# A change to a kernel

A Trainium2 kernel in raw Bass. Each change is traced through the code before it is run; then its result is given, and at the end why.

## The inputs

From the reference program:

~~~python
kernel_name = 'mk_conv_attn_hybrid_d2_conv_nchw1024_r4_f72ebf'
~~~

The reference program's inputs, by name, type and shape:

~~~text
x: float32 [16, 256, 16, 16]
L0_conv_cheb: float32 [3, 256, 256]
L0_conv_Theta: float32 [3, 16, 16]
L0_conv_W1: float32 [16]
L0_conv_W2: float32 [16, 16]
L0_conv_W3: float32 [16]
L0_conv_b_s: float32 [1, 256, 256]
L0_conv_V_s: float32 [256, 256]
L0_conv_U1: float32 [256]
L0_conv_U2: float32 [16, 256]
L0_conv_U3: float32 [16]
L0_conv_b_e: float32 [1, 16, 16]
L0_conv_V_e: float32 [16, 16]
L0_conv_tw: float32 [16, 16, 1, 3]
L0_conv_tb: float32 [16]
L0_conv_rw: float32 [16, 16]
L0_conv_rb: float32 [16]
L0_conv_gamma: float32 [16]
L0_conv_beta: float32 [16]
L1_attn_Wq: float32 [256, 256]
L1_attn_Wk: float32 [256, 256]
L1_attn_Wv: float32 [256, 256]
L1_attn_Wo: float32 [256, 256]
L1_attn_bo: float32 [256]
L1_ffn_router_w: float32 [16, 256]
L1_ffn_correction_bias: float32 [16]
L1_ffn_gate_w: float32 [16, 256, 64]
L1_ffn_up_w: float32 [16, 256, 64]
L1_ffn_down_w: float32 [16, 64, 256]
L1_ffn_shared_gate_w: float32 [512, 256]
L1_ffn_shared_up_w: float32 [512, 256]
L1_ffn_shared_down_w: float32 [256, 512]
~~~

## The kernel

This version passes the check below. Parts that the changes do not touch are left out, as marked.

~~~python
import concourse.bass as bass
from concourse import mybir
from collections import namedtuple
from contextlib import ExitStack
F32 = mybir.dt.float32
F32R = mybir.dt.float32r
I32 = mybir.dt.int32
ALU = mybir.AluOpType
ACT = mybir.ActivationFunctionType
AX = mybir.AxisListType
P = 128
B = 16
N = 256
T = 16
L = 256
PAIRS = B // 2
HEADS = 16
EXPERTS = 16
HIDDEN = 64
SHARED = 512
FF = EXPERTS * HIDDEN + SHARED
CHUNKS = FF // P
ROUTED = EXPERTS * HIDDEN // P
STEPS = CHUNKS
HALF = STEPS // 2
NEWTON = 3
BIG = 3e30
ROWS_OF_PAIR = 8 * 16
UNCHOSEN = -1e30
FILLER = -2e30
Room = namedtuple("Room", "x_s xT xg th sT um eTx r2 l2 a_s y_s zsq sg xb ab te eT eq stats mv gmv gsq gvar grstd smax ssum rinv "
                  "emax esum msum vsum vrstd")
SMALL = {}
CONST = {}
def columns(table, parts):
    at = 0
    for name, width in parts:
        table[name] = (at, at + width)
        at += width
    return at
N_SMALL = columns(SMALL, [("sides", 128), ("weigh_sides", 256), ("w3", 1), ("w2", 16), ("w1", 1), ("ve", 16),
                          ("be", 16), ("tb", 16), ("rb", 16), ("gamma", 16), ("beta", 16), ("bo", 2),
                          ("router", 32), ("corr", 16)])
N_CONST = columns(CONST, [("ident", 128), ("mean8", 128), ("heads16", 128), ("causal", 128), ("even", 1), ("odd", 1),
                          ("heads", 64)])
class Signal:
    def __init__(self, sem, names, early=()):
        self.sem, self.names, self.early = sem, names, early
        self.turns = {}
    def of(self, pair):
        return self.early[pair] if pair < len(self.early) else self.sem
    def at(self, pair, name):
        before = pair - len(self.early) if pair >= len(self.early) else 0
        return before * len(self.names) + self.names.index(name) + 1
    def mark(self, pair, name):
        turn = self.turns.get(pair, 0)
        assert self.names[turn] == name, (name, self.names[turn])
        self.turns[pair] = turn + 1
        return self.of(pair), 1
CHAINS = {
    "conv": "gn xg xT0 xT1 M prod Epre Eexp Erep lr p2 sp0 sp1 rv0 rv1 st0 st1 Y0 Y1 o0 o1 tc0 tc1".split(),
    "tail": "xb z1 z2 z3".split(),
    "attn": ("tok0 tok1 nrm xl0 xl1 k0 k1 v0 v1 q0 q1 kt kv dent rd S00 V00 S01 V01 S10 at0 V10 S11 V11 at1 wo0 wo1 exp").split(),
    "route": "tk0 tk1 nrm2 xn0 xn1 lg r1 r2 r3 r4 cb silu".split(),
}
def ffn_steps():
    steps = []
    for j in range(STEPS):
        steps += [f"gu{j}", f"h{j}"]
        steps.append(f"dn{j - 1}" if j else "dn_last")
        if not j:
            steps.append("out1")
        if j == HALF:
            steps.append("out0")
        steps.append(f"w{j}")
    return steps
def all_steps():
    late = ("dn_last", "out1")
    steps = [(p - (n in late), n) for p in range(PAIRS) for n in ffn_steps()][0:]
    return [s for s in steps if s[0] >= 0] + [(PAIRS - 1, n) for n in late]
CHAINS["ffn"] = ffn_steps()
CHAINS["warm"] = [f"hot{i}" for i in range(24)]
CHAINS["high"] = [f"high{i}" for i in range(14)]
CHAINS["low"] = [f"low{i}" for i in range(14)]
ONCE = ("warm", "high", "low")
ROOMS = 3
FIRST = {"conv": "gn", "tail": "xb", "attn": "tok0", "route": "tk0"}
AHEAD = {"conv": 1, "tail": 1, "attn": 0, "route": 0}
TURNS = (2, PAIRS - 2)
OPENING = """
    0:gn 0:xg 0:hot0 0:xT0 1:gn 1:xg 0:M 0:xT1 1:xT0 0:high0 0:hot1 0:hot2 0:Y0 2:gn 1:M 1:xT1 0:hot3 0:prod 0:Epre 0:hot4
    0:Eexp 0:high1 0:hot5 1:Y0 1:prod 2:xg 1:Epre 0:Erep 0:lr 0:hot6 1:Eexp 0:high2 2:xT0 0:p2 1:Erep 2:M 1:lr 0:sp0
    0:low0 0:hot7 0:rv0 0:xb 1:p2 0:sp1 0:st0 0:hot8 0:rv1 0:hot9 0:Y1 0:hot10 0:st1 0:o0 2:xT1 1:sp0 0:o1 0:tc0 1:rv0
    1:sp1 1:st0 0:tc1 0:high3 2:Y0 0:hot11 0:z1 0:hot12 1:rv1 2:prod 0:z2 0:low1 1:Y1 0:hot13 1:st1 0:z3 1:o0 2:Epre 1:o1
    2:Eexp 0:tok0 0:tok1 1:tc0 1:tc1 0:nrm 1:xb 1:z1 2:Erep 0:xl0 0:xl1 1:z2 2:lr 0:hot14 0:k0 1:z3 0:k1 0:v1 0:q0 0:v0
    0:kt 0:q1 0:high4 2:p2 0:hot15 0:hot16 0:high5 0:dent 0:kv 0:rd 0:low2 0:high6 0:S00 0:hot17 0:high7 2:sp0 0:V00 0:S01
    0:hot18 0:high8 0:hot19 0:low3 0:low4 0:at0 0:high9 2:rv0 0:hot20 0:V01 0:S10 0:hot21 2:sp1 2:st0 0:V10 0:low5 0:S11
    2:rv1 0:low6 0:hot22 0:V11 0:high10 0:at1 2:Y1 0:high11 0:wo0 0:wo1 0:hot23 0:tk0 0:tk1 0:nrm2 2:st1 2:o0 0:xn0 0:xn1
    0:low7 1:tok0 1:tok1 0:low8 0:lg 0:r1 1:nrm 0:r2 0:low9 0:low10 +2 2:o1 +1 2:xb 0:r3 1:xl0 1:xl1 2:tc0 +1 0:low11
    0:high12 0:silu 0:low12 0:high13 0:r4 0:cb 1:k0 +1 1:k1 1:v1 1:q0 +1 1:v0 1:kt +3 1:q1 +2 2:tc1 +1 0:low13 1:dent +2
    1:kv +1 1:rd +2 1:S00 +4 0:exp 1:V00 +2 2:z1 1:S01 +2 1:at0 +2 1:V01 +1 1:S10 +3 1:V10 +1 1:S11 +1 1:V11 +1 2:z2 1:at1
    +2 2:z3 +1 1:wo0 1:wo1 +3 1:tk0 1:tk1 +4 1:nrm2 +2 1:xn0 1:xn1 1:exp +1
"""
BODY = """
    +1 tok0 lg +1 gn tok1 +3 nrm xg +2 r1 xl0 +1 xT0 xl1 M +2 xT1 r2 k0 k1 v1 q0 v0 r3 +2 Y0 silu +1 r4 cb prod Epre Eexp
    kt q1 +2 Erep dent kv +1 rd lr +2 S00 +1 V00 +1 p2 +4 S01 +2 sp0 rv0 sp1 +1 st0 +2 at0 rv1 +1 V01 +1 S10 +1 Y1 +1 V10
    st1 o0 o1 xb tc0 tc1 z1 +1 S11 +3 V11 +1 at1 z2 +1 wo0 wo1 +1 tk0 +3 tk1 +4 nrm2 z3 +1 xn0 xn1 +1 exp +1
"""
CLOSING = """
    +1 7:tok0 7:tok1 +2 7:nrm +3 6:lg +1 6:r1 +1 7:xl0 7:xl1 6:r2 +1 6:r3 6:silu +1 6:r4 6:cb +2 7:k0 7:k1 7:v1 7:q0 7:v0
    7:kt 7:q1 +3 7:dent 7:kv +2 7:rd +1 7:S00 +2 7:V00 7:S01 7:at0 +1 7:V01 +1 7:S10 +4 7:V10 7:S11 +1 7:V11 +1 7:at1 +1
    7:wo0 +2 7:wo1 7:tk0 7:tk1 +4 7:nrm2 +2 7:xn0 +6 7:xn1 +4 7:lg 7:r1 +4 7:r2 +2 7:r3 7:silu +2 7:r4 7:cb +3 +16 7:exp
    +29
"""
def chain_of(name):
    return next(c for c in CHAINS if name in CHAINS[c])
# ... lines 117 to 119 left out
    def put(pair, name):
        if name[0] == "+":
            n = int(name[1:])
            out.extend(steps[:n])
            del steps[:n]
        else:
            out.append((pair, name))
# ... lines 127 to 142 left out
PROGRAM = program()
ORDER = [n for q, n in PROGRAM if q == PAIRS // 2]
def in_order(chain, results):
    return [r for n in ORDER if n in CHAINS[chain] for r in results.get(n, "").split()]
def chunks_of(j):
    k = (j + ROUTED // 2) % HALF
    return [2 * k, 2 * k + 1]
def routed(j):
    return chunks_of(j)[0] < ROUTED
ROUTED_STEPS = [j for j in range(STEPS) if routed(j)]
GROUPS = [f"{b}{lc}" for b in range(2) for lc in range(2)]
NO_TILE = ["xg", "rd", "Eexp", "rv0", "rv1", "nrm", "nrm2", "at0", "at1", "exp", "silu"] + ["V" + g for g in GROUPS] + CHAINS["tail"] + CHAINS["ffn"] + [n for c in ONCE for n in CHAINS[c]] + "lg r1 r2 r3 r4 cb".split()
RING = 4
def banks_of(name):
    return [f"{name}_{j}" for j in range({"S": 4, "Y": 4, "p2": 2}.get(name if name == "p2" else "" if name == "rd" else name[0], 0))] or [name]
FILLS = [(p, t) for p, n in PROGRAM if n not in NO_TILE for t in banks_of(n)]
PLACE = {f: i for i, f in enumerate(FILLS)}
def graph_attention_moe(nc, x, out, small, consts, cheb, theta, tconv, vsT, bsT, wqkvT, woT, gateT, upT, down):
    x_v = x.rearrange("(p b) (c n) f t -> p b n c (f t)", b=2, n=P)
    out_v = out.rearrange("(p b) (c n) f t -> p b n c (f t)", b=2, n=P)
    with ExitStack() as ctx:
        def sb(name, shape, dt=F32):
            return ctx.enter_context(nc.sbuf_tensor(name, shape, dt))
        def sem(name):
            return ctx.enter_context(nc.semaphore(name))
        with ExitStack() as loading:
            raw = loading.enter_context(nc.sbuf_tensor("raw_weights", [P, 2 * 768 + 4 * FF + CHUNKS * N], F32))[:, :]
# ... lines 170 to 195 left out
        def small_at(name, rows=P):
            a, b = SMALL[name]
            return sm[0:rows, a:b]
        def const_at(name, rows=P):
            a, b = CONST[name]
            return cs[0:rows, a:b]
        ident = const_at("ident")
        def views(whole):
            place = [0]
            def part(*shape):
                width = 1
                for n in shape:
                    width *= n
                v = whole[:, place[0]:place[0] + width]
                place[0] += width
                names = "abcd"[:len(shape)]
                if len(shape) == 1:
                    return v
                return v.rearrange(f"p ({' '.join(names)}) -> p {' '.join(names)}", **dict(zip(names, shape)))
            return part
        def conv_room(first, filters, x_f, little, rows):
            part = views(first)
            xT = part(2, 2, N)
            xg = part(2, 2, N)
            sT = part(2, 2, N)
            sT_f = first[:, 2048:3072]
            a_f, y_f = filters[:, 0:1536], filters[:, 1536:3072]
            part = views(little)
            ab = part(4, 64)
            te, eT, eq = (part(2 * T)[0:T].rearrange("p (b s) -> p b s", b=2) for i in range(3))
            stats = part(4, 6)
            mv, gmv = part(4, 2), part(4, 2)
            gsq, gvar, grstd = part(4), part(4), part(4)
            smax, ssum, rinv = part(2, 2), part(2, 2), part(2, 2)
            emax, esum = part(2)[0:T], part(2)[0:T]
            part = views(rows)
            return Room(
                x_s=x_f.rearrange("p (b m l) -> p b m l", b=2, m=2), xT=xT, xg=xg, th=xg, sT=sT, um=sT_f[:, 512:768],
                eTx=sT_f[0:T, 0:512].rearrange("p (b j f) -> p b j f", b=2, j=T), r2=sT_f[:, 0:256], l2=sT_f[:, 512:768],
                a_s=a_f.rearrange("p (k m n) -> p k m n", k=3, m=2),
                y_s=[v.rearrange("p (m c k s) -> p m c k s", m=2, c=2, k=3) for v in (y_f, first[:, 1024:2560])],
                zsq=a_f[:, 0:1024].rearrange("p (b r) -> p b r", b=2), sg=y_f[:, 0:1024].rearrange("p (b c n) -> p b c n", b=2, c=2),
                xb=[y_f[:, 1024:1536], a_f[:, 1024:1536]], ab=ab, te=te, eT=eT, eq=eq,
                stats=stats, mv=mv, gmv=gmv, gsq=gsq, gvar=gvar, grstd=grstd, smax=smax, ssum=ssum, rinv=rinv, emax=emax, esum=esum,
                msum=part(2, 32), vsum=part(2, 32), vrstd=part(2, 32))
        shared = sb("shared", [P, 7680])
        part = views(shared)
        xt = part(2, 2, N)
        k_f = part(2, 512)
        q_f = part(2, 512)
        q_eo = part(2, 2, 512)
        kvm = part(512)
        p_s = part(4, 512)
        zs = p_s[:, 0:2]
        ktok = p_s[:, 2]
        rd_s = xt.rearrange("p b c n -> p b (c n)")
        attn = q_eo[:, 0]
        rooms = [conv_room(shared[:, 0:3072], shared[:, 3072:6144], shared[:, 6144:7168], shared[:, 7168:7680], shared[:, 2816:3008]),
                 conv_room(raw[:, 3072:6144], raw[:, 6144:9216], raw[:, 9216:10240], sl, hb),
                 conv_room(*(sb(n, [P, w])[:, :] for n, w in (("first", 3072), ("filters", 3072), ("x_s", 1024), ("conv_small", 424), ("row_sums", 192))))]
        def room(p):
            return rooms[min(p, ROOMS - 1)]
        tst = sb("tst", [P, 4, 6])
        tmv = sb("tmv", [P, 4, 2])
        tve = sb("tve", [P, 4])
        trs = sb("trs", [P, 4])
        shift = sb("shift", [P, 4])
        normed_h = [sb(f"normed_h{i}", [P, 2, 512], F32R) for i in range(2)]
        normed_l = [sb(f"normed_l{i}", [P, 2, 512], F32R) for i in range(2)]
        v_s = sb("v_s", [P, 2, 2, 8, 48])
        minus_half = sb("minus_half", [P, 4])
        sc = sb("sc", [P, 4, EXPERTS])
        scb = sb("scb", [P, 4, EXPERTS])
        pair_room = sb("pairs", [P, 96])
        pairs = pair_room[:, :].rearrange("p (g s) -> p g s", s=6)
        gs = sb("gs", [P, 4, 10])
        gtop = sb("gtop", [P, 4, 8])
        gtake = sb("gtake", [P, 4, 8])
        emark = sb("emark", [P, 4, 20])
        gmark = emark[:, :, 0:10]
        gneg = sb("gneg", [P, 4, 4])
        es = sb("es", [P, 4, 20])
        etop = gtop
        etake = sb("etake", [P, 4, 8])
        wsel = pair_room[:, 0:64].rearrange("p (q e) -> p q e", q=4)
        wsum = sb("wsum", [P, 4])
        turned = sb("turned_weights", [P, 4 * EXPERTS])
        dens_kept = nc.dram_tensor("denominators_by_head", (2, 32, 512), F32).ap()
        rows_kept = nc.dram_tensor("weights_by_expert", (2, EXPERTS, 512), F32).ap()
        hh = sb("hh", [P, 2, 512], F32R)
        hl = sb("hl", [P, 2, 512], F32R)
        bank = [ctx.enter_context(nc.psum_tensor(f"ring{i}", [P, 512], F32)) for i in range(RING)]
        num = ctx.enter_context(nc.psum_tensor("num", [P, 512], F32))
        g_ps = ctx.enter_context(nc.psum_tensor("g_ps", [P, 512], F32))
        u_ps = ctx.enter_context(nc.psum_tensor("u_ps", [P, 512], F32))
        d_ps = ctx.enter_context(nc.psum_tensor("d_ps", [P, 512], F32))
        def tile(p, name):
            return bank[PLACE[p, name] % RING]
        def x1_at(p):
            return kept[:, p % 3]
        def x2_at(p):
            return kept[:, p % 3].rearrange("p c b l -> p c (b l)")
        def rows_of(p, b):
            return kept[:, p % 3, :, b, :].rearrange("p m (o t) -> p m o t", t=T)
        def early(name):
            return [sem(f"{name}_of_pair{p}") for p in range(ROOMS - 1)]
        load = {n: sem("load_" + n) for n in ("first", "small", "rest", "graph", "blocks")}
        x_loaded = sem("x_loaded")
        early_x_loaded = early("x_loaded")
        piece_loaded = [sem(f"piece_loaded{i}") for i in range(14)]
        rows_written = sem("rows_written")
        dens_written = sem("denominators_written")
        dens_spread = sem("denominators_spread")
        over_loaded = [sem(f"over_loaded{i}") for i in range(2)]
        piece_high = sem("piece_high")
        piece_low = sem("piece_low")
        out_stored = [sem(f"out_stored{i}") for i in range(3)]
        prep_dve = sem("prep_dve")
        prep_act = sem("prep_act")
        prep_pool = sem("prep_pool")
        prep_pe = sem("prep_pe")
        BI = ["0", "1"]
        tiles = lambda chain: in_order(chain, {n: n for n in CHAINS[chain] if n not in NO_TILE})
        filled = {c: Signal(sem(f"{c}_tile_filled"), tiles(c), early("conv_tile_filled") if c == "conv" else ()) for c in ("conv", "attn", "route")}
        def filled_at(p, name):
            sig = filled[chain_of(name)]
            return sig.of(p), sig.at(p, name)
        def fill(p, name):
            return filled[chain_of(name)].mark(p, name)
        conv_dve = Signal(sem("conv_by_dve"), in_order("conv", {
            "gn": "bn0 bn1 bn2 bn3 ag0 ag1 ag2 ag3 msq m2 gm gsq gvar", "xg": "xg0 xg1 xg2 xg3",
            "M": "um sums left0 right1 left1", "prod": "te", "Epre": "emax esub", "Eexp": "e1 e2 e3 e4 e5 esum erec ET", "Erep": "EW WE", "p2": "pb0 pb1", "tc0": "res0", "tc1": "res1",
            "sp0": "smax0", "sp1": "smax1", "rv0": "rinv0", "rv1": "rinv1", "st0": "A00 A01 A02", "st1": "A10 A11 A12"}), early("conv_by_dve"))
        conv_act = Signal(sem("conv_by_act"), in_order("conv", {
            "xT0": "xT0", "xT1": "xT1", "Y0": "y00 r00 y01 r01 y02 r02 y03 r03", "Y1": "y10 r10 y11 r11 y12 r12 y13 r13", "prod": "thE", "Epre": "expE", "lr": "l2 r20 r21",
            "p2": "th0 th1", "sp0": "ex00 ex01", "sp1": "ex10 ex11", "rv0": "ns00 ns01", "rv1": "ns10 ns11",
            "o0": "sg0", "o1": "sg1", "tc0": "relu0", "tc1": "relu1"}), early("conv_by_act"))
        conv_pool = Signal(sem("conv_by_pool"), in_order("conv", {"gn": "rstd", "Y0": "rb0", "Y1": "rb1"}), early("conv_by_pool"))
        conv_pe = Signal(sem("conv_by_pe"), in_order("conv", {"o0": "o00 o01"}), early("conv_by_pe"))
        tail_dve = Signal(sem("tail_by_dve"), in_order("tail", {
            "z1": "sum0 sum1 sub0 sub1",
            "z2": "vs0 vs1 vv half guess " + " ".join(f"yy{i} yv{i} y{i}" for i in range(NEWTON)), "z3": "n10 n30"}), early("tail_by_dve"))
        tail_act = Signal(sem("tail_by_act"), ["sq0", "sq1"], early("tail_by_act"))
        tail_pool = Signal(sem("tail_by_pool"), in_order("tail", {"xb": "xb0 xb1", "z1": "zg0 zg1", "z3": "n11 n31"}), early("tail_by_pool"))
        norm_names = {"0": "bs0 bs1", "1": "bs2 bs3 ba0 ba1 ba2 ba3 ve"}
        attn_dve = Signal(sem("attn_by_dve"), in_order("attn", {
            "tok0": norm_names["0"], "tok1": norm_names["1"], "nrm": "shift", "xl0": "lo0", "xl1": "lo1", "k0": "kmin0 k0",
            "k1": "kmin1 k1 scan00 scan01 scan10 scan11", "q0": "qmin0 q0 zq0", "q1": "qmin1 q1 zq1", "kv": "kvm", "dent": "da dr",
            **{"S" + g: " ".join(banks_of("S" + g)) for g in GROUPS}, "at0": "at0", "at1": "at1", "wo0": "x20", "wo1": "x21"}))
        attn_act = Signal(sem("attn_by_act"), in_order("attn", {
            "nrm": "nm0 nm1 nm2 nm3", "xl0": "hi0", "xl1": "hi1", "k0": "ek0", "k1": "ek1", "v0": "ve0 vo0", "v1": "ve1 vo1",
            "q0": "eq0", "q1": "eq1 qe0 qo0 qe1 qo1", "kt": "kt"}))
        attn_pool = Signal(sem("attn_by_pool"), ["rstd"])
        choose = " ".join(["et"] + [f"er{q}" for q in range(4)])
        route_dve = Signal(sem("route_by_dve"), in_order("route", {
            "tk0": norm_names["0"], "tk1": norm_names["1"], "nrm2": "shift", "xn0": "lo0", "xn1": "lo1",
            "lg": "low logits", "r1": "one sig sb p1 p2 p3 gs", "r2": "gx0 gx1 gx2 gx3 gt gr0 gr1 gr2 gr3 gn es", "r3": "ex0 ex1 ex2 ex3 " + choose,
            "r4": "ws wsum weps wrec wn", "cb": "cb"}))
        route_act = Signal(sem("route_by_act"), in_order("route", {
            "nrm2": "nm0 nm1 nm2 nm3", "xn0": "hi0", "xn1": "hi1", "lg": "eneg"}))
# ... lines 356 to 367 left out
        READ_OUT = {"gn": [(conv_dve, "gm")], "M": [(conv_dve, "um")], "prod": [(conv_dve, "te")],
# ... lines 369 to 390 left out
        def wait_fill(eng, i):
            turn, name = FILLS[i]
            for signal, result in READ_OUT[name]:
                eng.wait_ge(signal.of(turn), signal.at(turn, result))
        def wait_bank(eng, p, name):
            if PLACE[p, name] >= RING:
                wait_fill(eng, PLACE[p, name] - RING)
        LAST_IN = [max(i for i in range(len(FILLS)) if i % RING == r) for r in range(RING)]
        def alone(p):
            return p == PAIRS - 1
        def gate_up(p, j):
            return ((g_ps, u_ps), bank[0:2], bank[2:4])[j % 3 if alone(p) else 0]
        def per_row(v):
            return v.rearrange("p (m o) -> p m o", m=2).unsqueeze(3).to_broadcast([P, 2, T, T])
        def carry(dve):
            dve.memset(carrier[:, 0:1], 0.0)
        def mm3(eng, ps, wh, wl, xh, xl, start, stop, **how):
            eng.matmul(ps, wh, xh, start=start, stop=False, **how)
            eng.matmul(ps, wh, xl, start=False, stop=False, **how)
            return eng.matmul(ps, wl, xh, start=False, stop=stop, **how)
        def run(body):
            eng, front, route, ffn = body
            for p, name in PROGRAM:
                if name in CHAINS["ffn"]:
                    kind = name.rstrip("0123456789")
                    ffn(p, kind, int(name[len(kind):]) if kind != "dn_last" else STEPS - 1)
                elif name in ("lg", "r1", "r2", "r3", "r4", "cb"):
                    route(p, name)
                else:
                    front(p, name)
        wide = 768
        PIECES = []
        for c in range(2):
            PIECES.append((wqkvT[c * P:(c + 1) * P, :], wqkv_h[:, c, :], wqkv_l[:, c, :], raw[:, wide * c:wide * (c + 1)]))
        def feed_forward(w, high, low, at, k, half):
            part = slice(half * wide, (half + 1) * wide)
            PIECES.append((w[k * P:(k + 1) * P, part], high[:, k, part], low[:, k, part], raw[:, at + k * FF + part.start:at + k * FF + part.stop]))
        for half in (1, 0):
            feed_forward(gateT, gate_h, gate_l, 2 * wide, 0, half)
        EARLY_PIECES = len(PIECES)
        for half in (1, 0):
            feed_forward(gateT, gate_h, gate_l, 2 * wide, 1, half)
            for k in range(2):
                feed_forward(upT, up_h, up_l, 6 * wide, k, half)
        for k in (2, 3, 0, 1):
            third = slice(3 * k, 3 * k + 3)
            PIECES.append((down[3 * k * P:(3 * k + 3) * P, :].rearrange("(c j) n -> j c n", j=P), down_h[:, third, :], down_l[:, third, :],
                           raw[:, wide * (10 + k):wide * (11 + k)].rearrange("p (c n) -> p c n", c=3)))
        ONE_PART = 3 + 5
        BOTH_PARTS = 3 + 8
        ROUTED_DOWN = {2: 13, 3: 14, 4: 14, 5: 14}
        PREP_POOL = 10
        assert len(PIECES) == len(CHAINS["high"]) == len(CHAINS["low"])
        block = ctx.enter_context(nc.Block())
        @block.sync
        def _(sp):
            for b in range(2):
                sp.dma_start(rooms[0].x_s[:, b], x_v[0, b]).then_inc(early_x_loaded[0], 16)
            sp.dma_start(cs[:, 0:256], consts[:, 0:256]).then_inc(load["first"], 16)
            sp.dma_start(sm[:, :], small).then_inc(load["small"], 16)
            sp.dma_start(cs[:, 256:], consts[:, 256:]).then_inc(load["rest"], 16)
            for b in range(2):
                sp.dma_start(rooms[1].x_s[:, b], x_v[1, b]).then_inc(early_x_loaded[1], 16)
            for b in range(2):
                sp.dma_start(rooms[2].x_s[:, b], x_v[2, b]).then_inc(x_loaded, 16)
            sp.dma_start(theta_s[:, :, :, :], theta).then_inc(load["blocks"], 16)
            sp.dma_start(tconv_s[:, :, :], tconv).then_inc(load["blocks"], 16)
            sp.dma_start(vs_s[:, :, :], vsT.rearrange("(c j) k -> j c k", j=P)).then_inc(load["graph"], 16)
            sp.dma_start(bs_s[:, :, :], bsT.rearrange("(c j) k -> j c k", j=P)).then_inc(load["graph"], 16)
            for k in range(3):
                sp.dma_start(cheb_s[:, k], cheb[k].rearrange("(c m) n -> m c n", m=P)).then_inc(load["graph"], 16)
            sp.dma_start(wo_s[:, :, :], woT.rearrange("(c j) k -> j c k", j=P)).then_inc(load["graph"], 16)
            for i in range(len(PIECES)):
                if i == EARLY_PIECES:
                    sp.wait_ge(tail_dve.of(1), tail_dve.at(1, "n30"))
                    sp.wait_ge(tail_pool.of(1), tail_pool.at(1, "n31"))
                sp.dma_start(PIECES[i][3], PIECES[i][0]).then_inc(piece_loaded[i], 16)
            def prefetch(p):
                sp.wait_ge(tail_pool.of(p - 1), tail_pool.at(p - 1, "xb1"))
                for b in range(2):
                    sp.dma_start(rooms[ROOMS - 1].x_s[:, b], x_v[p, b]).then_inc(x_loaded, 16)
            def store(p, b):
                done = second_half if b else ffn_dve
                sp.wait_ge(done.of(p), done.at(p, f"out{b}"))
                sp.dma_start(out_v[p, b], x1_at(p)[:, :, b, :]).then_inc(out_stored[p % 3], 16)
            def keep_rows(p):
                sp.wait_ge(route_dve.of(p), route_dve.at(p, "cb"))
                by_block = rows_kept[p % 2].rearrange("e (h q a t) -> a q e h t", h=2, q=2, a=4)
                for a in range(4):
                    for q in range(2):
                        first = 32 * a + EXPERTS * q
                        sp.dma_start(by_block[a, q], turned[first:first + EXPERTS, :].rearrange("e (h t) -> e h t", h=2)).then_inc(rows_written, 16)
                sp.wait_ge(rows_written, ROWS_OF_PAIR * (p + 1))
            def spread_denominators(p):
                sp.wait_ge(attn_dve.of(p), attn_dve.at(p, "dr"))
                by_head = dens_kept[p % 2]
                sp.dma_start(by_head.rearrange("h (q l) -> q h l", l=P), rdh).then_inc(dens_written, 16)
                sp.wait_ge(dens_written, 16 * (p + 1))
                for c in range(2):
                    sp.dma_start(rd_s[:, c, :], by_head[8 * c:8 * c + 8].unsqueeze(1).to_broadcast([8, 16, 512])).then_inc(dens_spread, 16)
            def spread_rows(p, r):
                j = ROUTED_STEPS[r]
                if p or r > 1:
                    user = (p, ROUTED_STEPS[r - 2]) if r > 1 else (p - 1, ROUTED_STEPS[r - 2])
                    sp.wait_ge(ffn_dve.of(user[0]), ffn_dve.at(user[0], f"w{user[1]}"))
                first = 2 * chunks_of(j)[0]
                toks = slice(j // HALF * L, (j // HALF + 1) * L)
                for e in range(2):
                    source = rows_kept[p % 2].rearrange("(c e) l -> e c l", e=2)[e, first // 2:first // 2 + 2, toks]
                    sp.dma_start(over[64 * e:64 * e + 64, r % 2].rearrange("p (c l) -> p c l", c=2),
                                 source.unsqueeze(0).to_broadcast([64, 2, L])).then_inc(over_loaded[r % 2], 16)
            for p, name in PROGRAM:
                if name == "xb" and ROOMS - 1 <= p < PAIRS - 1:
                    prefetch(p + 1)
                if name in ("out0", "out1"):
                    store(p, int(name[3]))
                if name == "rd":
                    spread_denominators(p)
                if name == "cb":
                    keep_rows(p)
                    spread_rows(p, 0)
                    spread_rows(p, 1)
                if name[0] == "w" and name[1:].isdigit() and int(name[1:]) in ROUTED_STEPS[:-2]:
                    spread_rows(p, ROUTED_STEPS.index(int(name[1:])) + 2)
            for i in range(3):
                sp.wait_ge(out_stored[i], 32 * len(range(i, PAIRS, 3)))
        @block.gpsimd
        def _(pool):
            pool.memset(minus_half[:, :], -0.5).then_inc(prep_pool, 1)
            pool.memset(carrier[:, 1:2], 0.0).then_inc(prep_pool, 1)
            for r in rooms:
                pool.memset(r.ab[:, :, :], 0.0).then_inc(prep_pool, 1)
            pool.memset(gs[:, :, :], FILLER).then_inc(prep_pool, 1)
            pool.memset(gtake[:, :, :], FILLER).then_inc(prep_pool, 1)
            pool.memset(es[:, :, :], FILLER).then_inc(prep_pool, 1)
            pool.memset(etake[:, :, :], FILLER).then_inc(prep_pool, 1)
            pool.memset(v_s[:, :, :, :, :], 0.0).then_inc(prep_pool, 1)
            pool.wait_ge(prep_pool, 1)
            def front(p, name):
                g = room(p)
                if name == "gn":
                    pool.wait_ge(conv_dve.of(p), conv_dve.at(p, "gvar"))
                    pool.tensor_tensor(g.grstd[:, :], g.gvar[:, :], minus_half[:, 0:4], ALU.pow).then_inc(*conv_pool.mark(p, "rstd"))
                if name in ("Y0", "Y1"):
                    b = int(name[1])
                    if p == 0 and not b:
                        pool.wait_ge(prep_dve, 6)
                    pool.wait_ge(conv_act.of(p), conv_act.at(p, f"r{b}3"))
                    res = x1_at(p)[:, :, b, :].rearrange("p m (c s) -> p m c s", s=2 * T)
                    pool.tensor_tensor(res, res, bias[:, :, :].rearrange("p t o -> p (t o)").unsqueeze(1).to_broadcast([P, 8, 2 * T]).unsqueeze(1).to_broadcast([P, 2, 8, 2 * T]),
                                       ALU.add).then_inc(*conv_pool.mark(p, f"rb{b}"))
                if name == "xb":
                    if p == 0:
                        pool.wait_ge(load["small"], 16)
                    pool.wait_ge(conv_dve.of(p), conv_dve.at(p, "xg3"))
                    beta = small_at("beta").unsqueeze(1).to_broadcast([P, 2, T]).unsqueeze(2).to_broadcast([P, 2, T, T])
                    for b in range(2):
                        pool.wait_ge(*filled_at(p, f"o{b}"))
                        pool.tensor_tensor(g.xb[b].rearrange("p (m f t) -> p m f t", m=2, t=T), g.x_s[:, b].rearrange("p m (f t) -> p m f t", t=T),
                                           beta, ALU.add).then_inc(*tail_pool.mark(p, f"xb{b}"))
                if name == "z1":
                    gm = small_at("gamma").unsqueeze(1).to_broadcast([P, 2, T]).unsqueeze(2).to_broadcast([P, 2, T, T])
                    for b in range(2):
                        pool.wait_ge(tail_dve.of(p), tail_dve.at(p, f"sub{b}"))
                        pool.wait_ge(tail_act.of(p), tail_act.at(p, f"sq{b}"))
# ... lines 556 to 569 left out
            def ffn(p, kind, j):
                if kind == "w":
                    pool.wait_ge(ffn_act.of(p), ffn_act.at(p, f"hi{j}"))
                    pool.tensor_tensor(hl[:, j % 2, :], hb, hh[:, j % 2, :].bitcast(F32), ALU.subtract).then_inc(*ffn_pool.mark(p, f"lo{j}"))
# ... lines 574 to 578 left out
            def split(i):
                act.wait_ge(piece_loaded[i], 16)
                act.activation(PIECES[i][1], PIECES[i][3], ACT.Copy).then_inc(piece_high, 1)
            def heads(ps, c):
                return ps.rearrange("p (lc j e) -> p (lc j) e", lc=2, e=32)[:, :, 16 * c:16 * c + 16]
# ... lines 584 to 678 left out
            def route(p, name):
                if name == "lg":
                    act.wait_ge(route_dve.of(p), route_dve.at(p, "logits"))
                    act.activation(sc[:, :, :], sc[:, :, :], ACT.Exp, scale=-1.0).then_inc(*route_act.mark(p, "eneg"))
            def ffn(p, kind, j):
                if kind == "h":
                    act.wait_ge(ffn_pe.of(p), ffn_pe.at(p, f"g{j}"))
                    if alone(p) and j:
                        act.wait_ge(ffn_dve.of(p), ffn_dve.at(p, f"h{j - 1}"))
                    act.activation(sl, gate_up(p, j)[0][:, :], ACT.Silu).then_inc(*ffn_act.mark(p, f"si{j}"))
                if kind == "w":
                    act.wait_ge(ffn_dve.of(p), ffn_dve.at(p, f"w{j}" if routed(j) else f"h{j}"))
                    act.activation(hh[:, j % 2, :], hb, ACT.Copy).then_inc(*ffn_act.mark(p, f"hi{j}"))
            run((act, front, route, ffn))
        @block.vector
        def _(dve):
            def prepare():
                dve.wait_ge(load["small"], 16)
                dve.wait_ge(load["first"], 16)
                dve.tensor_scalar(ve_h[:, :, :], small_at("ve", T).unsqueeze(1).to_broadcast([T, 4, T]), 0.5, None, ALU.mult).then_inc(prep_dve, 1)
                dve.tensor_copy(iw1[:, 0:16], const_at("ident", T)[:, 0:16]).then_inc(prep_dve, 1)
                dve.tensor_copy(iw1[:, 16:17], small_at("w1", T)).then_inc(prep_dve, 1)
                dve.tensor_copy(iw1[:, 17:18], small_at("w1", T)).then_inc(prep_dve, 1)
                dve.wait_ge(prep_act, 1)
                dve.tensor_tensor(router[:, :, 1, :], small_at("router").rearrange("p (k e) -> p k e", k=2), router[:, :, 0, :].bitcast(F32), ALU.subtract).then_inc(prep_dve, 1)
                dve.tensor_tensor(bias[:, :, :], small_at("tb").unsqueeze(1).to_broadcast([P, 2, T]), small_at("rb").unsqueeze(1).to_broadcast([P, 2, T]),
                                  ALU.add).then_inc(prep_dve, 1)
            def split(i):
                _, high, low, whole = PIECES[i]
                dve.wait_ge(piece_high, i + 1)
                dve.tensor_tensor(low, whole, high.bitcast(F32), ALU.subtract).then_inc(piece_low, 1)
            def layer_stats(p, sig, t, b):
                for lc in range(2):
                    q = 2 * b + lc
                    dve.bn_stats(tst[:, q, :], t[:, lc * N:(lc + 1) * N]).then_inc(*sig.mark(p, f"bs{q}"))
            def gather_stats(p, sig):
                dve.wait_ge(sig.of(p), sig.at(p, "bs3"))
                carry(dve)
                for q in range(4):
                    dve.bn_aggr(tmv[:, q, :], tst[:, q, :]).then_inc(*sig.mark(p, f"ba{q}"))
                dve.wait_ge(sig.of(p), sig.at(p, "ba3"))
                dve.tensor_scalar(tve[:, :], tmv[:, :, 1], 1e-5, None, ALU.add).then_inc(*sig.mark(p, "ve"))
            def norm_shift(p, sig, pool_sig):
                dve.wait_ge(pool_sig.of(p), pool_sig.at(p, "rstd"))
                dve.scalar_tensor_tensor(shift[:, :], tmv[:, :, 0], -1.0, trs[:, :], ALU.mult, ALU.mult).then_inc(*sig.mark(p, "shift"))
            def own(sig, p, name):
                dve.wait_ge(sig.of(p), sig.at(p, name))
# ... lines 726 to 884 left out
                    dve.wait_ge(attn_act.of(p), attn_act.at(p, "e" + name))
                    dve.tensor_scalar(f[:, c, :], f[:, c, :], 1.0, None, ALU.min).then_inc(*at.mark(p, f"{name[0]}min{c}"))
                    own(at, p, f"{name[0]}min{c}")
                    dve.scalar_tensor_tensor(f[:, c, :], t[:, :], 0.0, f[:, c, :], ALU.max, ALU.add).then_inc(*at.mark(p, name))
                if name == "k1":
                    for c in range(2):
                        own(at, p, f"k{c}")
                        for b in range(2):
                            k_b = k_f[:, c, b * L:(b + 1) * L]
                            dve.tensor_tensor_scan(zs[:, c, b * L:(b + 1) * L], k_b, k_b, 0.0, ALU.add, ALU.max).then_inc(*at.mark(p, f"scan{c}{b}"))
                if name in ("q0", "q1"):
                    c = int(name[1])
                    own(at, p, name)
                    dve.tensor_tensor(zs[:, c, :], zs[:, c, :], q_f[:, c, :], ALU.mult).then_inc(*at.mark(p, f"zq{c}"))
                if name == "kv":
                    dve.tensor_tensor(kvm[:, :].rearrange("p (q e) -> p q e", q=4), t[:, :].rearrange("p (q e) -> p q e", q=4),
                                      const_at("heads16").unsqueeze(1).to_broadcast([P, 4, P]), ALU.mult).then_inc(*at.mark(p, "kvm"))
                if name == "dent":
                    if p:
                        dve.wait_ge(dens_written, 16 * p)
                    dve.tensor_scalar(rdh, t[:, 0:P], 1e-5, None, ALU.add).then_inc(*at.mark(p, "da"))
                    own(at, p, "da")
                    dve.reciprocal(rdh, rdh).then_inc(*at.mark(p, "dr"))
                if name[0] == "S":
                    at_group = GROUPS.index(name[1:])
                    dve.wait_ge(*filled_at(p, name))
                    if not at_group:
                        dve.wait_ge(*filled_at(p, "dent"))
                        dve.wait_ge(*filled_at(p, "kv"))
                    if at_group:
                        dve.wait_ge(pv_done.of(p), pv_done.at(p, "V" + GROUPS[at_group - 1]))
                    for j, n in enumerate(banks_of(name)):
                        dve.tensor_tensor(p_s[:, j, :].rearrange("p (h l) -> p h l", h=4), tile(p, n)[:, :].rearrange("p (h l) -> p h l", h=4),
                                          const_at("causal").unsqueeze(1).to_broadcast([P, 4, P]), ALU.mult).then_inc(*at.mark(p, n))
                if name in ("at0", "at1"):
                    b = int(name[2])
                    dve.wait_ge(pv_done.of(p), pv_done.at(p, f"V{b}1"))
                    dve.wait_ge(dens_spread, 16 * 2 * (p + 1))
                    dve.tensor_tensor(attn[:, :, b * L:(b + 1) * L], num[:, :].rearrange("p (c l) -> p c l", c=2),
                                      rd_s[:, :, b * L:(b + 1) * L], ALU.mult).then_inc(*at.mark(p, f"at{b}"))
                if name in ("wo0", "wo1"):
                    c = int(name[2])
                    dve.scalar_tensor_tensor(x2_at(p)[:, c, :], t[:, :], small_at("bo")[:, c:c + 1], x2_at(p)[:, c, :],
                                             ALU.add, ALU.add).then_inc(*at.mark(p, f"x2{c}"))
                if name in ("tk0", "tk1"):
                    layer_stats(p, rt, t, int(name[2]))
                    if name == "tk1":
                        gather_stats(p, rt)
                if name == "nrm2":
                    norm_shift(p, rt, route_pool)
                if name in ("xn0", "xn1"):
                    c = int(name[2])
                    dve.wait_ge(route_act.of(p), route_act.at(p, f"hi{c}"))
                    dve.tensor_tensor(normed_l[p % 2][:, c, :], t[:, :], normed_h[p % 2][:, c, :].bitcast(F32), ALU.subtract).then_inc(*rt.mark(p, f"lo{c}"))
            def route(p, name):
                rt = route_dve
                if name == "lg":
                    dve.wait_ge(route_pe.of(p), route_pe.at(p, "lg"))
                    by_part = num[:, 0:128].rearrange("p (q s e) -> p q s e", q=4, s=2)
                    dve.tensor_copy(scb[:, :, :], by_part[:, :, 1, :]).then_inc(*rt.mark(p, "low"))
                    own(rt, p, "low")
                    dve.tensor_tensor(sc[:, :, :], by_part[:, :, 0, :], scb[:, :, :], ALU.add).then_inc(*rt.mark(p, "logits"))
                if name == "r1":
                    route_groups(p, rt)
                if name == "r2":
                    route_choose_groups(p, rt)
                if name == "r3":
                    route_choose_experts(p, rt)
                if name == "r4":
                    route_weights(p, rt)
                if name == "cb":
                    if p:
                        dve.wait_ge(rows_written, ROWS_OF_PAIR * p)
                    own(rt, p, "wn")
                    dve.transpose(turned[:, :], wsel.rearrange("p q e -> p (q e)")).then_inc(*rt.mark(p, "cb"))
            def route_groups(p, rt):
                dve.wait_ge(route_act.of(p), route_act.at(p, "eneg"))
                dve.tensor_scalar(sc[:, :, :], sc[:, :, :], 1.0, None, ALU.add).then_inc(*rt.mark(p, "one"))
                own(rt, p, "one")
                dve.reciprocal(sc[:, :, :], sc[:, :, :]).then_inc(*rt.mark(p, "sig"))
                own(rt, p, "sig")
                dve.tensor_tensor(scb[:, :, :], sc[:, :, :], small_at("corr").unsqueeze(1).to_broadcast([P, 4, EXPERTS]), ALU.add).then_inc(*rt.mark(p, "sb"))
                own(rt, p, "sb")
                g = scb[:, :, :].rearrange("p q (g e) -> p (q g) e", e=4)
                dve.tensor_tensor(pairs[:, :, 0:3], g[:, :, 0:3], g[:, :, 1:4], ALU.add).then_inc(*rt.mark(p, "p1"))
                dve.tensor_tensor(pairs[:, :, 3:5], g[:, :, 0:2], g[:, :, 2:4], ALU.add).then_inc(*rt.mark(p, "p2"))
                dve.tensor_tensor(pairs[:, :, 5:6], g[:, :, 0:1], g[:, :, 3:4], ALU.add).then_inc(*rt.mark(p, "p3"))
                own(rt, p, "p3")
                dve.tensor_reduce(gs[:, :, 0:4], pairs[:, :, :].rearrange("p (q g) s -> p q g s", q=4), AX.X, ALU.max).then_inc(*rt.mark(p, "gs"))
            def route_choose_groups(p, rt):
                own(rt, p, "gs")
                carry(dve)
                for q in range(4):
                    dve.max(gtop[:, q, :], gs[:, q, :]).then_inc(*rt.mark(p, f"gx{q}"))
                own(rt, p, "gx3")
                dve.tensor_copy(gtake[:, :, 0:2], gtop[:, :, 0:2]).then_inc(*rt.mark(p, "gt"))
                own(rt, p, "gt")
                carry(dve)
                for q in range(4):
                    dve.match_replace(gmark[:, q, :], gtake[:, q, :], gs[:, q, :], BIG).then_inc(*rt.mark(p, f"gr{q}"))
                own(rt, p, "gr3")
                dve.tensor_scalar(gneg[:, :, :], gmark[:, :, 0:4], BIG / 2, UNCHOSEN, ALU.is_lt, ALU.mult).then_inc(*rt.mark(p, "gn"))
                own(rt, p, "gn")
                dve.tensor_tensor(es[:, :, 0:16].rearrange("p q (g e) -> p q g e", e=4), scb[:, :, :].rearrange("p q (g e) -> p q g e", e=4),
                                  gneg[:, :, :].unsqueeze(3).to_broadcast([P, 4, 4, 4]), ALU.add).then_inc(*rt.mark(p, "es"))
            def route_choose_experts(p, rt):
                own(rt, p, "es")
                carry(dve)
                for q in range(4):
                    dve.max(etop[:, q, :], es[:, q, 0:16]).then_inc(*rt.mark(p, f"ex{q}"))
                own(rt, p, "ex3")
                dve.tensor_copy(etake[:, :, 0:4], etop[:, :, 0:4]).then_inc(*rt.mark(p, "et"))
                own(rt, p, "et")
                carry(dve)
                for q in range(4):
                    dve.match_replace(emark[:, q, :], etake[:, q, :], es[:, q, :], BIG).then_inc(*rt.mark(p, f"er{q}"))
            def route_weights(p, rt):
                own(rt, p, "er3")
                dve.scalar_tensor_tensor(wsel[:, :, :], emark[:, :, 0:16], BIG / 2, sc[:, :, :], ALU.is_ge, ALU.mult).then_inc(*rt.mark(p, "ws"))
                own(rt, p, "ws")
                dve.tensor_reduce(wsum[:, :], wsel[:, :, :], AX.X, ALU.add).then_inc(*rt.mark(p, "wsum"))
                own(rt, p, "wsum")
                dve.tensor_scalar(wsum[:, :], wsum[:, :], 1e-20, None, ALU.add).then_inc(*rt.mark(p, "weps"))
                own(rt, p, "weps")
                dve.reciprocal(wsum[:, :], wsum[:, :]).then_inc(*rt.mark(p, "wrec"))
                own(rt, p, "wrec")
                dve.tensor_tensor(wsel[:, :, :], wsel[:, :, :], wsum[:, :].unsqueeze(2).to_broadcast([P, 4, EXPERTS]), ALU.mult).then_inc(*rt.mark(p, "wn"))
            def ffn(p, kind, j):
                if kind == "h":
                    dve.wait_ge(ffn_pe.of(p), ffn_pe.at(p, f"u{j}"))
                    dve.wait_ge(ffn_act.of(p), ffn_act.at(p, f"si{j}"))
                    if p or j:
                        dve.wait_ge(ffn_pool.of(p), ffn_pool.at(p, f"lo{j}") - 1)
                    dve.tensor_tensor(hb, sl, gate_up(p, j)[1][:, :], ALU.mult).then_inc(*ffn_dve.mark(p, f"h{j}"))
                if kind == "w" and routed(j):
                    r = ROUTED_STEPS.index(j)
                    dve.wait_ge(over_loaded[r % 2], 32 * (p * len(ROUTED_STEPS) // 2 + r // 2 + 1))
                    dve.wait_ge(ffn_dve.of(p), ffn_dve.at(p, f"h{j}"))
                    dve.tensor_tensor(hb, hb, over[:, r % 2, :], ALU.mult).then_inc(*ffn_dve.mark(p, f"w{j}"))
                if kind == "out":
                    if j:
                        dve.wait_ge(last_down.of(p), last_down.at(p, "dn"))
                    else:
                        dve.wait_ge(ffn_pe.of(p), ffn_pe.at(p, f"dn{HALF - 1}"))
                    kept_half = x2_at(p)[:, :, j * L:(j + 1) * L]
                    dve.tensor_tensor(kept_half, d_ps[:, :].rearrange("p (m l) -> p m l", m=2), kept_half, ALU.add).then_inc(*(second_half if j else ffn_dve).mark(p, f"out{j}"))
            run((dve, front, route, ffn))
        @block.tensor
        def _(pe):
            pe.wait_ge(load["first"], 16)
            def split_products(t, cols, rhs_h, rhs_l, wh, wl):
                for k in range(2):
                    last = mm3(pe, t, wh[:, k, cols], wl[:, k, cols], rhs_h[:, k, :], rhs_l[:, k, :], k == 0, k == 1)
                return last
            def scores(p, name):
                b, lc = map(int, name[1:])
                cols = slice(b * L + lc * P, b * L + lc * P + P)
                for n in banks_of(name):
                    wait_bank(pe, p, n)
                for c in range(2):
                    for j, n in enumerate(banks_of(name)):
                        rows = slice(32 * j, 32 * j + 32)
                        last = pe.matmul(tile(p, n)[:, 2 * c * P:(2 * c + 2) * P], k_f[rows, c, cols], q_eo[rows, :, c, cols],
                                         start=True, stop=True, tile_position=(32 * j, 0))
                last.then_inc(*fill(p, name))
# ... lines 1050 to 1258 left out
            def route(p, name):
                t = num
                if name == "lg":
                    pe.wait_ge(route_dve.of(p), route_dve.at(p, "lo1"))
                    for q in range(4):
                        cols = slice(q * P, (q + 1) * P)
                        for k in range(2):
                            pe.matmul(t[:, q * 32:(q + 1) * 32], normed_h[p % 2][:, k, cols], router[:, k].rearrange("p s e -> p (s e)"), start=(k == 0), stop=False)
                            last = pe.matmul(t[:, q * 32:q * 32 + 16], normed_l[p % 2][:, k, cols], router[:, k, 0, :], start=False, stop=(k == 1))
                    last.then_inc(*route_pe.mark(p, name))
# ... lines 1269 to 1308 left out
def kernel(**inputs):
# ... lines 1310 to 1315 left out
    def rows(v):
        return _np.broadcast_to(v, (P, v.shape[-1]))
    def by_tf(v):
        return _np.concatenate([v] * 8, axis=0)
    def short(v):
        full = _np.zeros((P, v.shape[1]), f32)
        full[:v.shape[0]] = v
        return full
# ... lines 1324 to 1362 left out
    for name, v in given.items():
        v = _np.ascontiguousarray(v)
        arrays[f"in_{name}"] = v
        args[name] = nc.dram_tensor(f"in_{name}", v.shape, _mybir.dt.from_np(v.dtype), kind="ExternalInput").ap()
    args["out"] = nc.dram_tensor("out_x", a["x"].shape, F32, kind="ExternalOutput").ap()
# ... lines 1368 to 1371 left out
~~~

## The check

Each version is built for the chip and then run in the instruction-level simulator with its race detector on. The run must end, and the outputs must be finite and agree with the reference within bounds. A version can fail by a data race, a semaphore race, a deadlock, NaN or inf, wrong values, a read of memory that it has not written, or a refusal by the build. The simulator fills memory that was never written with NaN and refuses most reads of bytes that still belong to an earlier tile. The race detector takes semaphore waits and drains, with what follows from them, as order. Queue order serves between TensorE's matmuls and transposes, except in the row-tile case below; on another engine it does not order a compute instruction's write after an earlier compute instruction's read, whatever the distance. It also counts as data races, when nothing orders them, two engines on one PSUM bank and 32-partition quadrant, reads included; two matmuls from different row tiles of one tiling mode into one bank and quadrant; and two Pool instructions in which different Q7 cores both read or both write the same 16 partitions, the cores being counted from each operand's start partition. A wait on an engine's compute instruction covers its earlier compute instructions. Most reads of SBUF or PSUM bytes last written under another tensor's name are refused, padding included.

## Change 1, to the kernel above

~~~diff
--- before.py
+++ after.py
@@ -25,7 +25,6 @@
 HALF = STEPS // 2
 NEWTON = 3
 BIG = 3e30
-ROWS_OF_PAIR = 8 * 16
 UNCHOSEN = -1e30
 FILLER = -2e30
 Room = namedtuple("Room", "x_s xT xg th sT um eTx r2 l2 a_s y_s zsq sg xb ab te eT eq stats mv gmv gsq gvar grstd smax ssum rinv "
@@ -476,11 +475,8 @@
             def keep_rows(p):
                 sp.wait_ge(route_dve.of(p), route_dve.at(p, "cb"))
                 by_block = rows_kept[p % 2].rearrange("e (h q a t) -> a q e h t", h=2, q=2, a=4)
-                for a in range(4):
-                    for q in range(2):
-                        first = 32 * a + EXPERTS * q
-                        sp.dma_start(by_block[a, q], turned[first:first + EXPERTS, :].rearrange("e (h t) -> e h t", h=2)).then_inc(rows_written, 16)
-                sp.wait_ge(rows_written, ROWS_OF_PAIR * (p + 1))
+                sp.dma_start(by_block, turned[:, :].rearrange("(a q e) (h t) -> a q e h t", a=4, q=2, h=2)).then_inc(rows_written, 16)
+                sp.wait_ge(rows_written, 16 * (p + 1))
             def spread_denominators(p):
                 sp.wait_ge(attn_dve.of(p), attn_dve.at(p, "dr"))
                 by_head = dens_kept[p % 2]
@@ -954,7 +950,7 @@
                     route_weights(p, rt)
                 if name == "cb":
                     if p:
-                        dve.wait_ge(rows_written, ROWS_OF_PAIR * p)
+                        dve.wait_ge(rows_written, 16 * p)
                     own(rt, p, "wn")
                     dve.transpose(turned[:, :], wsel.rearrange("p q e -> p (q e)")).then_inc(*rt.mark(p, "cb"))
             def route_groups(p, rt):
~~~

### Trace

1. Diff, in order.
   - Hunk 1 removes `ROWS_OF_PAIR = 8 * 16`.
   - Hunk 2, `keep_rows`, replaces eight SP DMAs (each from 16 partitions of `turned` to DRAM `rows_kept[p % 2]`) by one DMA over all 128 partitions. The wait on `rows_written` becomes `16 * (p + 1)`.
   - Hunk 3, vector `cb`, changes `dve.wait_ge(rows_written, ROWS_OF_PAIR * p)` to `16 * p`.

2. Removed name. The printed uses of `ROWS_OF_PAIR` were the wait in `keep_rows` and the wait in `cb`; both are rewritten. The omitted parts of `ffn`, `front`, `weigh` and others are not guessed at.

3. Semaphore count. The old code made 8 DMAs of 16 per pair, so 128 per pair. The new code makes one DMA of 16. For p=0 SP waits for 16, for p=4 for 80, for p=7 for 128. Vector waits for 16 at p=1, 64 at p=4 and 112 at p=7 before rewriting `turned`. Could two DMAs share the count in flight? SP waits for its full increment inside `keep_rows(p)` before it can issue the next pair's DMA, and that DMA also follows `route_dve` at `cb`. Only one is in flight, so a partial count cannot stand in for another DMA's completion.

4. Data ordering. SP waits for `route_dve.at(p, "cb")`, which is on the `dve.transpose` that writes `turned`. `spread_rows(p, 0)` and `spread_rows(p, 1)` come after the full wait on SP, so their DRAM reads follow the write. For the reuse of `rows_kept[p % 2]` two pairs later, SP's write order against the earlier spreads is not weakened: the earlier `over_loaded` and `ffn_dve` waits are untouched. The DRAM range and the alternation are the same as before.

5. Index mapping. `turned` is [128, 64]; `(a q e)` is 4 x 2 x 16 = 128 and `(h t)` is 2 x 32 = 64. The old first partition was `32 * a + EXPERTS * q`, the same as in the new view. At a=0, q=0 partitions 0..15 go to tokens 0..31 and 256..287. At a=2, q=1 partitions 80..95 go to offsets 128 + 64 = 192 and 448. At a=3, q=1 partitions 112..127 go to 224 and 480. As a plain array assignment the mapping is exact, 8192 elements on each side.

6. Shape of the new operands. The DRAM view has, in elements, a: step 32 count 4; q: step 128 count 2; e: step 512 count 16; h: step 256 count 2; t: step 1 count 32. Can neighbours merge? a and q do not, since 32 is not 2 x 128. q and e do not, since 128 is not 16 x 512. e and h do not, since 512 times nothing fits that order: e steps 512 and h spans exactly 2 x 256 = 512, so e and h do merge into step 256 count 32.

7. Correction to step 6: e and h merge on the DRAM side, which leaves a, q, (e h), t, four dimensions. The SBUF view is a: 32 partitions, q: 16 partitions, e: 1 partition, then h and t contiguous. Its a, q, e collapse to 128 partitions and its h, t to 64 elements. A common walk of both sides still needs a, q, (e h) and t. On the SBUF side e and h also merge flat (64 = 2 x 32), but that crosses from partitions into columns, so keeping partitions apart gives five: a, q, e, h, t.

8. Is that a legal DMA operand? The removed slices needed `e h t`, three dimensions. The other printed DMAs need at most three: `x_v[p, b]` is n, c, (f t); the `over` load is 64, 2, L; the denominator spread is 8, 16, 512. The new one needs four or five on every reading. The Trainium skill, in "SBUF — State Buffer", describes an engine operand as a start address with a 4-D set of steps and counts; it does not state a plain DMA's limit as the builder applies it.

9. If the builder took it unsplit, would the data be right? "DMA: Bandwidth & Descriptors" in the Trainium skill says that an SBUF-side pattern whose later dimensions step whole partitions builds but mis-addresses: partition comes from dim 0 alone. Here q steps 16 rows of 64 fp32, which is 4096 bytes along the same partition, past the 256-byte row of `turned`. That would read other tensors' bytes. A collapse to one partition dimension avoids this.

10. Weighing. The semaphore counts, ordering and element mapping hold. The fault is the operand of the merged `sp.dma_start(by_block, ...)`, met in construction before any execution. A refusal over dimensions that cannot be balanced ranks first; a foreign read or wrong routing weights would follow only if the build accepted it. The forecast is a build refusal.

Verdict before the run: the build refuses it (chance of passing: 12 in 100).

### Result

The version was refused by the build.

~~~text
AssertionError: Cannot rearrange SBTensorHandle or PSumTensorHandle across different partitions
  line 1364, in kernel: graph_attention_moe(nc, **args)
  line 444, in graph_attention_moe: @block.sync
  line 506, in _: keep_rows(p)
  line 478, in keep_rows: sp.dma_start(by_block, turned[:, :].rearrange("(a q e) (h t) -> a q e h t", a=4, q=2, h=2)).then_inc(rows_written, 16)
~~~

## Trying a fix

The message says that an SBUF or PSUM handle cannot be rearranged across partitions. Line 478 is the new `sp.dma_start`, whose source splits the 128 partitions of `turned` by `(a q e)`; the change brought this in by merging eight slices whose partition dimension stayed whole. Lines 506, 444 and 1364 only lead there. A repair needs `turned[:, :]` as 128 x 64 and a destination of that shape. In the old layout row steps are 32 for `a`, 128 for `q` and 512 for `e`, so they cannot become one dimension. Storing 128 x 64 rows in `rows_kept` keeps one write. `spread_rows` must then gather: expert `first + 2 * c + e`, one `q`, four blocks of 32 tokens. That makes eight reads, thus 128 counts per step in vector `w`, in place of 32.

~~~diff
--- before.py
+++ after.py
@@ -281,5 +281,5 @@
         turned = sb("turned_weights", [P, 4 * EXPERTS])
         dens_kept = nc.dram_tensor("denominators_by_head", (2, 32, 512), F32).ap()
-        rows_kept = nc.dram_tensor("weights_by_expert", (2, EXPERTS, 512), F32).ap()
+        rows_kept = nc.dram_tensor("weights_by_expert", (2, P, 4 * EXPERTS), F32).ap()
         hh = sb("hh", [P, 2, 512], F32R)
         hl = sb("hl", [P, 2, 512], F32R)
@@ -475,6 +475,5 @@
             def keep_rows(p):
                 sp.wait_ge(route_dve.of(p), route_dve.at(p, "cb"))
-                by_block = rows_kept[p % 2].rearrange("e (h q a t) -> a q e h t", h=2, q=2, a=4)
-                sp.dma_start(by_block, turned[:, :].rearrange("(a q e) (h t) -> a q e h t", a=4, q=2, h=2)).then_inc(rows_written, 16)
+                sp.dma_start(rows_kept[p % 2], turned[:, :]).then_inc(rows_written, 16)
                 sp.wait_ge(rows_written, 16 * (p + 1))
             def spread_denominators(p):
@@ -491,9 +490,12 @@
                     sp.wait_ge(ffn_dve.of(user[0]), ffn_dve.at(user[0], f"w{user[1]}"))
                 first = 2 * chunks_of(j)[0]
-                toks = slice(j // HALF * L, (j // HALF + 1) * L)
+                by_expert = rows_kept[p % 2].rearrange("(a q e) (h t) -> q h e a t", a=4, q=2, h=2)
                 for e in range(2):
-                    source = rows_kept[p % 2].rearrange("(c e) l -> e c l", e=2)[e, first // 2:first // 2 + 2, toks]
-                    sp.dma_start(over[64 * e:64 * e + 64, r % 2].rearrange("p (c l) -> p c l", c=2),
-                                 source.unsqueeze(0).to_broadcast([64, 2, L])).then_inc(over_loaded[r % 2], 16)
+                    for c in range(2):
+                        for q in range(2):
+                            source = by_expert[q, j // HALF, first + 2 * c + e]
+                            at = c * L + q * P
+                            sp.dma_start(over[64 * e:64 * e + 64, r % 2, at:at + P].rearrange("p (a t) -> p a t", a=4),
+                                         source.unsqueeze(0).to_broadcast([64, 4, 32])).then_inc(over_loaded[r % 2], 16)
             for p, name in PROGRAM:
                 if name == "xb" and ROOMS - 1 <= p < PAIRS - 1:
@@ -1015,5 +1017,5 @@
                 if kind == "w" and routed(j):
                     r = ROUTED_STEPS.index(j)
-                    dve.wait_ge(over_loaded[r % 2], 32 * (p * len(ROUTED_STEPS) // 2 + r // 2 + 1))
+                    dve.wait_ge(over_loaded[r % 2], 128 * (p * len(ROUTED_STEPS) // 2 + r // 2 + 1))
                     dve.wait_ge(ffn_dve.of(p), ffn_dve.at(p, f"h{j}"))
                     dve.tensor_tensor(hb, hb, over[:, r % 2, :], ALU.mult).then_inc(*ffn_dve.mark(p, f"w{j}"))
~~~

The SBUF source now keeps its partition dimension whole, and only DRAM views are permuted. Each read has three dimensions: 64, 4 and 32. Token order stays `q`, `a`, `t` within half `h`, and the eight reads fill 128 x 512 of `over` once. Each `over_loaded` semaphore ends at 128 x 32 = 4096, against 1024 before. That larger count, or a left-out wait on it, is the main new risk; the printed reuse waits remain, so a pass is likely. Chance of passing: 84 in 100.

The patched version passed the check.

The run confirms that the refused operand is gone, that one write of 128 x 64 with eight gathering reads gives right values, and that counts up to 4096 are accepted; nothing ran on a chip. The patch cures the fault for the check and keeps the single write. It gives up the compact reads: each routed step now issues eight loads in place of two, in 32-token runs. "A repair needs" was too strong: the eight sliced writes of the kernel above also pass, and the new layout is one way to keep a single write.

## Why change 1 failed

The deciding rule is that a rearrange of a raw SBUF or PSUM tensor handle may split only its free dimensions; the partition dimension may be sliced, but not split. It comes from the builder's message. The page "DMA: Bandwidth & Descriptors" of the Trainium skill gives the related rule that the partition comes from dim 0 alone.

The loops protected these lines before: `turned[first:first + EXPERTS, :]` takes partitions by slicing, and `"e (h t) -> e h t"` splits only the columns. A DRAM view could be split freely.

On a chip. The build refuses this version, so no program exists and nothing reaches a chip.

The trace in hindsight. The forecast of a build refusal was right, but by a wrong cause. Step 10 blames "dimensions that cannot be balanced"; the builder objects to the partition split, while it evaluates the argument and before `sp.dma_start` is called. Step 9 cited the right principle, "partition comes from dim 0 alone", but applied it only "If the builder took it unsplit".

Step 6 first lists e and h under "Can neighbours merge?" with "e and h do not", which is false; 2 x 256 = 512, as the same step then says. Step 8 says "The other printed DMAs need at most three"; `theta_s[:, :, :, :]` is written with four, and whether they merge is not shown.

The runs do not settle whether the merged write's walk of four or five dimensions would meet a limit, since the refusal comes before the DMA call and the patched write has only two dimensions. Its run does bear out the counts of 16 per pair on `rows_written` from step 3.

To carry over. When several DMAs over partition slices are merged into one, check first whether a rearrange splits the SBUF operand's partition dimension. The same holds for any rearrange of a raw SBUF or PSUM tensor handle: only the free dimensions may be split, and this is decided before any count of DMA dimensions matters.
